# A change to a kernel

A Trainium2 kernel in raw Bass. Each change is traced through the code before it is run; then its result is given, and at the end why.

## The inputs

From the reference program:

~~~python
kernel_name = 'mk_xattn_ffn_d2_seqx_r4_8812b3'
~~~

The reference program's inputs, by name, type and shape:

~~~text
x: float32 [4, 512, 512]
ctx_1024: float32 [4, 512, 256]
L0_xattn_in_proj_w: float32 [512, 256]
L0_xattn_conv_w: float32 [512, 4]
L0_xattn_conv_b: float32 [512]
L0_xattn_x_proj_w: float32 [48, 512]
L0_xattn_dt_proj_w: float32 [512, 16]
L0_xattn_dt_proj_b: float32 [512]
L0_xattn_A_log: float32 [512, 16]
L0_xattn_D: float32 [512]
L0_ffn_router_w: float32 [512, 8]
L0_ffn_gate_w: float32 [8, 512, 512]
L0_ffn_up_w: float32 [8, 512, 512]
L0_ffn_down_w: float32 [8, 512, 512]
L0_ffn_shared_gate_w: float32 [512, 512]
L0_ffn_shared_up_w: float32 [512, 512]
L0_ffn_shared_down_w: float32 [512, 512]
L1_xattn_in_proj_w: float32 [512, 256]
L1_xattn_conv_w: float32 [512, 1, 4]
L1_xattn_conv_b: float32 [512]
L1_xattn_x_proj_w: float32 [48, 512]
L1_xattn_dt_proj_w: float32 [512, 16]
L1_xattn_dt_proj_b: float32 [512]
L1_xattn_A_log: float32 [512, 16]
L1_xattn_D: float32 [512]
L1_ffn_gate_w: float32 [8, 512]
L1_ffn_shared_gate_w: float32 [1, 512]
L1_ffn_shared_gate_up_w: float32 [2816, 512]
L1_ffn_shared_down_w: float32 [512, 1408]
L1_ffn_w13: float32 [8, 704, 512]
L1_ffn_w2: float32 [8, 512, 352]
~~~

## The kernel

This version passes the check below. Parts that the changes do not touch are left out, as marked.

~~~python
from contextlib import ExitStack
import concourse.bass as bass
from concourse import mybir
F32 = mybir.dt.float32
I32 = mybir.dt.int32
U32 = mybir.dt.uint32
ALU = mybir.AluOpType
ACT = mybir.ActivationFunctionType
AX = mybir.AxisListType.X
P = 128
B, L, D = 4, 512, 512
T = B * L // P
# ... lines 13 to 16 left out
DK = D // P
FS = 1408
# ... lines 19 to 27 left out
def at_least(eng, sem, n):
    if not (isinstance(n, int) and n <= 0):
        eng.wait_ge(sem, n)
def in_pairs(eng, n, body, beside=None, count=0):
# ... lines 32 to 48 left out
class Chain:
    def __init__(self, eng, sem, per=0, turn=0, base=0):
        self.eng, self.sem, self.n, self.turn, self.per, self.base = eng, sem, 0, turn, per, base
    def __call__(self, ins):
        self.n += 1
        ins.then_inc(self.sem, 1)
# ... lines 55 to 57 left out
def program(nc, x, ctxT, mix, moe0, moe1, out):
    ctx = ExitStack()
    with ctx:
# ... lines 61 to 73 left out
        Y = sb("Y", [P, T, L])
# ... lines 75 to 80 left out
        W = sb("W", [P, 12 * 512])
# ... lines 82 to 127 left out
        x_in = nc.alloc_semaphore(name="x_in")
# ... lines 129 to 143 left out
        def projections():
# ... lines 145 to 148 left out
            th_done, u_done, xd_done, xds_done = sem("p_th_done"), sem("p_u_done"), sem("p_xd_done"), sem("p_xds_done")
# ... lines 150 to 154 left out
            def sync(sp, mid):
# ... lines 156 to 176 left out
                sp.dma_start(X[:, :, :], x.rearrange("(t p) d -> p t d", p=P)).then_inc(x_in, 16)
                for n, (k, b) in enumerate(ORDER):
                    if k == 1:
                        sp.wait_ge(u_done, (n + 1) * NJ)
                        sp.dma_start(u1_d[b], Y[:, b * NJ:(b + 1) * NJ, :]).then_inc(u_out[b], 16)
                    if n == 2 * B - 1:
                        mid()
# ... lines 184 to 187 left out
            def tensor(pe, mid):
# ... lines 189 to 199 left out
                def x_proj(n, j):
# ... lines 201 to 204 left out
                    pe.wait_ge(u_done, n * NJ + j + 1)
                    nc.tensor.matmul(XD[0:48, :], xprT[k][:, j, :], Y[:, b * NJ + j, :], start=j == 0,
# ... lines 207 to 209 left out
                for n in range(2 * B):
# ... lines 211 to 214 left out
                    if n == B + 1:
                        mid(pe)
# ... lines 217 to 219 left out
            def scalar(act, mid):
# ... lines 221 to 231 left out
                for n, (k, b) in enumerate(ORDER):
                    for j in range(NJ):
# ... lines 234 to 237 left out
                        at_least(act, u_done, n * NJ + j - 1)
# ... lines 239 to 242 left out
                        if j == 1 and n:
                            copy_xd(n - 1)
                        if n == B + 2:
                            mid(j)
                    tanh(n, NJ - 1)
                    if n == B:
                        for i in range(2):
                            act.wait_ge(late_in[i], (64, 48)[i])
                            nc.scalar.activation(An[i][:, :, :], An[i][:, :, :], ACT.Exp).then_inc(expa, 1)
                copy_xd(2 * B - 1)
            def vector(dve, mid):
                for i in range(2):
                    nc.vector.memset(xpad[i][:, 0:3], 0.0).then_inc(pad0, 1)
                link = Chain(dve, chain)
                for k in (1, 0):
                    dve.wait_ge(par_in[k], 48)
                    link(nc.vector.tensor_scalar_mul(cw[k][:, :, :], cw[k][:, :, :], 0.5))
                    link(nc.vector.tensor_scalar_mul(cbias[k][:, :], cbias[k][:, :], 0.5))
                def u_of(n, j):
                    k, b = ORDER[n]
                    dve.wait_ge(th_done, n * NJ + j + 1)
                    if k == 0 and j == 0:
                        dve.wait_ge(u_out[b], 16)
                    nc.vector.scalar_tensor_tensor(Y[:, b * NJ + j, :], cth[j % 2], 1.0, cv[j % 2],
                                                   ALU.add, ALU.mult).then_inc(u_done, 1)
                for n, (k, b) in enumerate(ORDER):
                    for j in range(NJ):
                        dve.wait_ge(tap_done, n * NJ + j + 1)
                        for w in range(1, NTAP):
                            ins = nc.vector.scalar_tensor_tensor(cv[j % 2], xpad[j % 2][:, w:w + L], cw[k][:, j, w:w + 1],
                                                                 cv[j % 2], ALU.mult, ALU.add)
                            if w < NTAP - 1:
                                link(ins)
                            if w == 1 and j:
# ... lines 277 to 283 stand in the diff
            def stats(dve):
                dve.wait_ge(x_in, 16)
                dve_stats(dve, stat_done, mean_done)
            def rstds(pool):
                pool_rstd(pool, mean_done, rstd_done)
            def free(eng, name):
                if name == "sp big":
                    eng.wait_ge(xp_done, 2 * B * NJ)
                if name == "sp W":
                    eng.wait_ge(xd_done, 2 * B * NJ)
                    eng.wait_ge(u_done, 2 * B * NJ)
                if name == "sp rows of layer 1":
                    eng.wait_ge(x1_out, 32 * B)
                    for b in range(B):
                        eng.wait_ge(u_out[b], 16)
                if name == "pe":
                    eng.wait_ge(xds_done, B + 1)
                    eng.wait_ge(late_in[0], 64)
                if name == "act":
                    eng.wait_ge(chain, 4 + 2 * B * NJ * (NTAP - 2) + 2)
                if name == "act gates":
                    eng.wait_ge(rstd_done, 5)
            return sync, tensor, scalar, gpsimd, vector, stats, rstds, free, bc_out
        def scan_stage(side):
            proj_sp, proj_pe, proj_act, proj_pool, proj_dve, stats, rstds, free, bc_out = projections()
            GROUPS = 2 * B * NJ
            B_in, C_in = [sem(f"s_B_in{c}") for c in range(4)], [sem(f"s_C_in{c}") for c in range(4)]
            dt_done, pre_read, t_done, sp_l = sem("s_dt_done"), sem("s_dt_read"), sem("s_exp_done"), sem("s_log_done")
            poly_done, delta_done, du_done = sem("s_poly_done"), sem("s_delta_done"), sem("s_du_done")
            dA_done, dBu_done, scan_done, hC_done = sem("s_dA_done"), sem("s_dBu_done"), sem("s_scan_done"), sem("s_hC_done")
            sum_done, y_done, picked, pool_added, sq_done = (sem("s_" + a) for a in ("sum_done", "y_done", "picked", "pair_added", "square_done"))
            dt1_in, u1_in, zeroed = sem("s_dt1_in"), [sem(f"s_u1_in{b}") for b in range(B)], sem("s_zeroed")
            H, YS = bank[0:4], bank[4]
            hC = [wk(6), wk(7), wk(8), wk(19)]
# ... lines 318 to 341 left out
            def loads(sp):
# ... lines 343 to 349 left out
                def u1(b):
                    side.past(sp, "v_done", (b + 1) * NJ)
                    sp.dma_start(Y[:, b * NJ:(b + 1) * NJ, :], u1_d[b]).then_inc(u1_in[b], 16)
                def first_chunks():
                    free(sp, "sp big")
# ... lines 355 to 358 left out
                free(sp, "sp W")
                side.before("sp", sp)
                for g, i, vb, n in steps():
# ... lines 362 to 369 left out
                    if g == 0 and i == 2:
                        free(sp, "sp rows of layer 1")
# ... lines 372 to 387 left out
            def tensor(pe):
# ... lines 389 to 404 left out
                def first_step(pe):
                    free(pe, "pe")
                    dt_proj(0)
                proj_pe(pe, first_step)
                side.before("pe", pe)
# ... lines 410 to 427 left out
            def scalar(act):
# ... lines 429 to 449 left out
                free(act, "act")
                side.before("act", act)
                for g, i, vb, n in steps():
# ... lines 453 to 460 left out
                    if g == 1 and i == 0:
                        free(act, "act gates")
                    if vb <= B:
                        side.gate("act", act, vb, *divmod(n, NS))
# ... lines 465 to 472 left out
            def pool_du(pool, g):
# ... lines 474 to 476 left out
                nc.gpsimd.tensor_tensor(du[g % 2], delta[g % 2], Y[:, g % (B * NJ), :], ALU.mult).then_inc(du_done, 1)
            def gpsimd(pool):
# ... lines 479 to 482 left out
                side.before("pool", pool)
# ... lines 484 to 522 left out
            def dve_y(dve, g):
                j, k, gy = g % NJ, g // NJ // B, g % (B * NJ)
                dve.wait_ge(sum_done, sums0[g + 1])
                nc.vector.scalar_tensor_tensor(Y[:, gy, :], Y[:, gy, :], dsk[k][:, j:j + 1], YS[:, :],
                                               ALU.mult, ALU.add).then_inc(y_done, 1)
            def vector(dve):
# ... lines 529 to 533 left out
                side.before("dve", dve)
# ... lines 535 to 579 left out
        def wset(k):
            if k == 0:
                return [W[:, 2048 * i:2048 * (i + 1)].rearrange("p (c f) -> p c f", c=DK) for i in range(3)]
            F = moes[k].F
            R = work[:, 8 * 512:8 * 512 + 2 * DK * F + 3 * D]
            return [R[:, 0:DK * F].rearrange("p (c f) -> p c f", c=DK),
                    R[:, DK * F:2 * DK * F].rearrange("p (c f) -> p c f", c=DK),
                    R[:, 2 * DK * F:].rearrange("p (c n) -> p c n", c=3)]
        def route_parts(k, room, count_bank):
# ... lines 589 to 591 left out
            ch, io, pfx, ex = sem(n + "chain"), sem(n + "iota"), sem(n + "prefix"), sem(n + "exp")
# ... lines 593 to 630 left out
            def scalar(act):
                act.wait_ge(ex, 1)
                nc.scalar.activation(exb, exb, ACT.Exp).then_inc(ex, 1)
            def vector(dve):
# ... lines 635 to 663 left out
                V.memset(nt, 0.0).then_inc(ex, 1)
                yield
                dve.wait_ge(pfx, 2)
                dve.wait_ge(ex, 2)
# ... lines 668 to 712 left out
        class Shared:
            START, END, FRAME, PIECES = 15, 51, 14, 64
            ADD, ROUND = (8, 9, 11, 12), (7, 8, 10, 11)
            def __init__(self, w):
                self.w = w
                made_by = {"dve": "zg_done x_done st_done mv_done xn_done h1_done h_done lg_read added",
                           "act": "z_done zt_done xT_done s_done hT_done",
                           "pe": "vtr_done xtr_done g_done u_done lg_done htr_done d_done",
# ... lines 721 to 724 left out
                self.W0 = wset(0)
                self.G, self.U, self.TB = bank[5], bank[6], bank[7]
                self.xn, self.xT, self.sg, self.hT = wk(12), [wk(13), wk(14)], wk(15), wk(16)
                self.zth = self.xn
# ... lines 729 to 731 left out
            def before(self, name, eng):
                for a in self.made_by[name]:
                    eng.sem_inc(self.S[a], 1)
                if name == "sp":
                    eng.dma_start(rw[:, 0:DK * E].rearrange("p (c e) -> p c e", c=DK),
                                  self.w["router"].rearrange("(c p) e -> p c e", p=P)).then_inc(self.w_in, 16)
                    for i, m in enumerate(("shared_gate", "shared_up", "shared_down")):
                        eng.dma_start(self.W0[i], self.w[m].rearrange("(c p) f -> p c f", p=P)).then_inc(self.w_in, 16)
# ... lines 740 to 743 left out
            def step(self, name, eng, b, n):
                last = isinstance(b, int) and b == B
                if name != "act":
                    self.gate(name, eng, b, *divmod(n, NS))
                if isinstance(b, int) and b == 0:
                    return
                t0 = b * NJ - NJ
                run = {"sp": self.sync, "pe": self.tensor, "act": self.scalar, "dve": self.vector, "pool": self.gpsimd}[name]
                run(eng, b, t0, n, [])
                run(eng, b, t0, None, self.pieces(n, last))
            def gate(self, name, eng, b, j, i):
# ... lines 755 to 763 left out
                if name == "act" and i == 5:
                    self.past(eng, "z_done", g + 1)
                    self.past(eng, "zg_done", g)
                    if not first:
                        used = b * NJ - NJ + (j + 1 if j else 0)
                        self.past(eng, "xtr_done", used)
# ... lines 770 to 774 left out
                if name == "pool" and i == 8:
                    eng.wait_ge(self.y_done, g + 1)
                    self.past(eng, "zg_done", g + 1)
                    nc.gpsimd.tensor_tensor(v, v, Y[:, g, :], ALU.mult).then_inc(self.S["v_done"], 1)
            def bn(self, r, X_t):
                nc.vector.bn_stats(bst[:, r % 2, :], X_t).then_inc(self.S["st_done"], 1)
            def vector(self, dve, b, t0, n, at):
                S, past = self.S, self.past
                banks = [self.G, self.U, self.TB, self.G]
# ... lines 784 to 795 left out
                for r, m in at:
# ... lines 797 to 805 left out
                    if done is not None:
                        past(dve, "d_done", t0 + done + 1)
                        nc.vector.tensor_tensor(X[:, t0 + done, :], X[:, t0 + done, :], self.TB[:, :], ALU.add).then_inc(S["added"], 1)
                    if r < NJ:
                        if m == 9:
                            past(dve, "s_done", t0 + r + 1)
                            nc.vector.scalar_tensor_tensor(self.sg, self.sg, 1.0, self.G[:, :], ALU.add, ALU.mult).then_inc(S["h1_done"], 1)
                        if m == 11:
                            past(dve, "h1_done", t0 + r + 1)
                            past(dve, "u_done", t0 + r + 1)
                            nc.vector.scalar_tensor_tensor(self.sg, self.sg, 0.5, self.U[:, :], ALU.mult, ALU.mult).then_inc(S["h_done"], 1)
# ... lines 817 to 819 left out
            def norm(self, dve, b, t0, r):
                self.past(dve, "rstd_done", t0 + r + 1)
                self.past(dve, "xtr_done", t0 + r)
                self.past(dve, "xn_out", (t0 + r) * 16)
                gates = max(r - 1, 0) if not (isinstance(b, int) and b == B) else 0
                self.past(dve, "zg_done", b * NJ + gates)
                nc.vector.tensor_scalar(self.xn, X[:, t0 + r, :], mvr[:, r, 0:1], rstd[:, t0 + r, 0:1],
# ... lines 827 to 844 left out
            def product(self, dst, at, w, c, done):
                ins = nc.tensor.matmul(dst[:, :], at[:, c * P:(c + 1) * P], w[:, c, :], start=c == 0, stop=c == DK - 1)
                if c == DK - 1:
                    ins.then_inc(self.S[done], 1)
            def tensor(self, pe, b, t0, n, at):
                S, past = self.S, self.past
                for r, (dst, free, count) in enumerate(((self.G, "lg_read", 0), (self.U, "hT_done", 0),
                                                        (self.TB, "added", 0), (self.G, "x_done", 1))):
                    if n == self.ROUND[r]:
                        if r == 0:
                            past(pe, "v_done", b * NJ)
                        past(pe, free, t0 + count)
# ... lines 857 to 859 left out
                if n == self.START - 1:
                    past(pe, "xn_done", t0 + 1)
                    past(pe, "x_done", t0 + NJ)
                    self.transpose(self.TB, self.xn, "xtr_done")
                for r, m in at:
                    if m == 0 and r:
                        past(pe, "h_done", t0 + r)
                        self.transpose(self.U, self.sg, "htr_done")
                    if r < NJ:
                        if m == 1:
                            pe.wait_ge(self.w_in, 64)
                            past(pe, "xT_done", t0 + r + 1)
                        if m == 1 and r:
                            past(pe, "lg_read", t0 + r)
                        if 1 <= m <= 4:
                            self.product(self.G, self.xT[r % 2], self.W0[0], m - 1, "g_done")
                        if m == 6 and r:
                            past(pe, "hT_done", t0 + r)
                        if 6 <= m <= 9:
                            self.product(self.U, self.xT[r % 2], self.W0[1], m - 6, "u_done")
                        if m == 11:
                            past(pe, "h1_done", t0 + r + 1)
# ... lines 882 to 885 left out
                    if m == 6 and r < NJ - 1:
                        past(pe, "xn_done", t0 + r + 2)
                        if r > 1:
                            past(pe, "added", t0 + r - 1)
                        self.transpose(self.TB, self.xn, "xtr_done")
                    d0 = 10 if r < NJ else 4
                    if d0 <= m < d0 + DK and r:
                        if m == d0:
                            past(pe, "hT_done", t0 + r)
                            past(pe, "xT_done", t0 + min(r + 2, NJ))
                            past(pe, "added", t0 + r - 1)
                        self.product(self.TB, self.hT, self.W0[2], m - d0, "d_done")
            def scalar(self, act, b, t0, n, at):
                S, past = self.S, self.past
                def copy_xT(r):
                    past(act, "xtr_done", t0 + r + 1)
                    past(act, "lg_done", t0 + max(r - 1, 0))
                    nc.scalar.copy(self.xT[r % 2], self.TB[:, :]).then_inc(S["xT_done"], 1)
                if n == self.START + 1:
                    copy_xT(0)
                for r, m in at:
                    if (m == 5 if r < NJ else m == 2) and r:
                        past(act, "htr_done", t0 + r)
                        past(act, "d_done", t0 + r - 1)
                        nc.scalar.copy(self.hT, self.U[:, :]).then_inc(S["hT_done"], 1)
                    if m == 8 and r < NJ:
                        past(act, "g_done", t0 + r + 1)
                        past(act, "htr_done", t0 + r)
                        nc.scalar.activation(self.sg, self.G[:, :], ACT.Tanh, scale=0.5).then_inc(S["s_done"], 1)
                    if m == 12 and r < NJ - 1:
                        copy_xT(r + 1)
            def sync(self, sp, b, t0, n, at):
                for tile in ([0] if n == self.START - 1 else []) + [r + 1 for r, m in at if m == 6 and r < NJ - 1]:
                    self.past(sp, "xn_done", t0 + tile + 1)
                    sp.dma_start(xn_d[t0 + tile], self.xn).then_inc(self.S["xn_out"], 16)
        class Experts:
            PIECES = 14
            def __init__(self, k, w):
                self.k, self.w, self.N, self.F, self.chunks = k, w, moes[k].tiles, moes[k].F, moes[k].chunks
                names = "xT_done xtr_done g_done s_done h1_done u_done h_done htr_done hT_done d_done yo_done y_out g_in u_in d_in"
                self.S = {a: sem(f"e{k}_" + a) for a in names.split()}
# ... lines 927 to 933 stand in the diff
                self.sg, self.hT, self.yo = wk(at[4]), wk(at[5]), wk(at[6])
                self.d_per = 16 if k == 0 else 32
                if k == 1:
                    self.yo = [Y[:, 3 * NJ + q, :] for q in range(2)]
            def one(self, name, eng, t, m):
# ... lines 939 to 952 stand in the diff
            def load(self, sp, t, dst, name, signal, used=None, count=0):
                e = sp.value_load(eid[0:1, bass.ds(t, 1)], min_val=0, max_val=E - 1)
                if used:
                    at_least(sp, self.S[used], count)
                if self.k == 1 and name == "down":
                    sp.dma_start(dst[:, 0:2, :], self.w["down"][e].rearrange("p (c n) -> p c n", c=2)).then_inc(self.S[signal], 16)
                    sp.dma_start(dst[0:self.F - 2 * P, 2, :], self.w["down_last"][e]).then_inc(self.S[signal], 16)
                else:
                    sp.dma_start(dst, self.w[name][e].rearrange("p (c f) -> p c f", c=DK)).then_inc(self.S[signal], 16)
# ... lines 962 to 968 stand in the diff
                if m == 5 and self.has(t, 1, N) and self.has(t, 0, N):
                    self.load(sp, t + 1, self.wg, "gate", "g_in", "g_done", t + 1)
                if m == 5 and self.has(t, 2, N):
                    sp.wait_ge(S["xtr_done"], t + 1)
                    sp.dma_start(self.xn[q], self.xs[t + 2]).then_inc(self.x_in[q], 16)
                if m == 9 and self.has(t, 1, N) and self.has(t, 0, N):
                    self.load(sp, t + 1, self.wu, "up", "u_in", "u_done", t + 1)
            def transpose_x(self, pe, t, q):
                pe.wait_ge(self.x_in[q], (t - q) * 8 + 16)
                at_least(pe, self.S["yo_done"], t - 2)
                for c in range(DK):
                    last = nc.tensor.transpose(self.TB[:, c * P:(c + 1) * P], self.xn[q][:, c * P:(c + 1) * P], ident[:, :])
                last.then_inc(self.S["xtr_done"], 1)
            def tensor(self, pe, t, q, m):
                S, N = self.S, self.N
                if m == 0 and self.has(t, -1, N):
                    pe.wait_ge(S["h_done"], t)
                    for c, (f0, fn) in enumerate(self.chunks):
                        last = nc.tensor.transpose(self.U[0:fn, c * P:(c + 1) * P], self.sg[:, f0:f0 + fn], ident[:, :])
                    last.then_inc(S["htr_done"], 1)
                if 1 <= m <= 4 and self.has(t, 0, N):
                    if m == 1:
                        pe.wait_ge(S["xT_done"], t + 1)
                        pe.wait_ge(S["g_in"], (t + 1) * 16)
                    c = m - 1
                    ins = nc.tensor.matmul(self.G[:, 0:self.F], self.xT[q][:, c * P:(c + 1) * P], self.wg[:, c, :], start=c == 0, stop=c == DK - 1)
                    if m == 4:
                        ins.then_inc(S["g_done"], 1)
                if m == 5 and self.has(t, 1, N):
                    self.transpose_x(pe, t + 1, 1 - q)
                if 6 <= m <= 9 and self.has(t, 0, N):
                    if m == 6:
                        at_least(pe, S["hT_done"], t)
                        pe.wait_ge(S["u_in"], (t + 1) * 16)
                    c = m - 6
                    ins = nc.tensor.matmul(self.U[:, 0:self.F], self.xT[q][:, c * P:(c + 1) * P], self.wu[:, c, :], start=c == 0, stop=c == DK - 1)
                    if m == 9:
                        ins.then_inc(S["u_done"], 1)
                if 10 <= m < 10 + len(self.chunks) and self.has(t, -1, N):
                    if m == 10:
                        pe.wait_ge(S["hT_done"], t)
                        pe.wait_ge(S["xT_done"], t + 2 if self.has(t, 1, N) else N)
                        at_least(pe, S["yo_done"], t - 1)
# ... lines 1012 to 1018 stand in the diff
            def copy_xT(self, act, t, q):
                act.wait_ge(self.S["xtr_done"], t + 1)
                at_least(act, self.S["u_done"], t - 1)
                nc.scalar.copy(self.xT[q], self.TB[:, :]).then_inc(self.S["xT_done"], 1)
            def scalar(self, act, t, q, m):
                S, N = self.S, self.N
                if m == 3 and self.has(t, -2, N):
                    act.wait_ge(S["d_done"], t - 1)
                    if self.k == 0:
                        at_least(act, S["y_out"], (t - 2) * 16)
                        nc.scalar.copy(self.yo, self.TB[:, :]).then_inc(S["yo_done"], 1)
                    else:
                        if t == 2:
                            act.wait_ge(self.meta_in, 16)
                        if t >= 4:
                            act.wait_ge(self.acc_done, self.acc_turn("expert", t - 4) * 16)
                        nc.scalar.activation(self.yo[q], self.TB[:, :], ACT.Copy,
                                             scale=meta[:, t - 2, 1:2].bitcast(F32)).then_inc(S["yo_done"], 1)
                if m == 5 and self.has(t, -1, N):
                    act.wait_ge(S["htr_done"], t)
                    at_least(act, S["d_done"], t - 1)
                    if self.F == D:
                        nc.scalar.copy(self.hT, self.U[:, :]).then_inc(S["hT_done"], 1)
                    else:
                        nc.scalar.copy(self.hT[:, 0:2 * P], self.U[:, 0:2 * P])
                        nc.scalar.copy(self.hT[0:self.F - 2 * P, 2 * P:3 * P], self.U[0:self.F - 2 * P, 2 * P:3 * P]).then_inc(S["hT_done"], 1)
                if m == 8 and self.has(t, 0, N):
                    at_least(act, S["htr_done"], t)
                    act.wait_ge(S["g_done"], t + 1)
                    nc.scalar.activation(self.sg[:, 0:self.F], self.G[:, 0:self.F], ACT.Tanh, scale=0.5).then_inc(S["s_done"], 1)
                if m == 9 and self.has(t, 1, N):
                    self.copy_xT(act, t + 1, 1 - q)
            def vector(self, dve, t, q, m):
                S, N = self.S, self.N
                if m == 9 and self.has(t, 0, N):
                    dve.wait_ge(S["s_done"], t + 1)
                    sg = self.sg[:, 0:self.F]
                    nc.vector.scalar_tensor_tensor(sg, sg, 1.0, self.G[:, 0:self.F], ALU.add, ALU.mult).then_inc(S["h1_done"], 1)
                if m == 12 and self.has(t, 0, N):
                    dve.wait_ge(S["h1_done"], t + 1)
                    dve.wait_ge(S["u_done"], t + 1)
                    sg = self.sg[:, 0:self.F]
                    nc.vector.scalar_tensor_tensor(sg, sg, 0.5, self.U[:, 0:self.F], ALU.mult, ALU.mult).then_inc(S["h_done"], 1)
        class Beside(Shared):
# ... lines 1063 to 1068 left out
            def __init__(self, w):
                super().__init__(w)
                self.ex = Experts(0, w)
                room = Y[:, 2 * NJ:4 * NJ, :].rearrange("p t l -> p (t l)")
# ... lines 1073 to 1075 left out
                self.routed, self.cleared = sem("t0_routed"), sem("t0_rows_cleared")
# ... lines 1077 to 1079 left out
            def route(self, name, eng, at):
# ... lines 1081 to 1087 left out
                if name == "dve":
# ... lines 1089 to 1093 left out
                    if at == self.ROUTE["dve"][-1]:
                        eng.sem_inc(self.routed, 1)
            def scatter(self, name, eng, t):
                if name == "sp" and 0 <= t < T:
                    if t == 0:
                        self.past(eng, "xn_out", 16 * T)
                        eng.wait_ge(self.routed, 1)
# ... lines 1101 to 1103 left out
                if name == "act" and 0 <= t - 1 < T:
                    t -= 1
                    if t == 0:
                        eng.wait_ge(self.routed, 1)
# ... lines 1108 to 1110 left out
                if name == "pool" and 0 <= t - 2 < T:
                    t -= 2
                    if t == 0:
                        eng.wait_ge(self.routed, 1)
# ... lines 1115 to 1122 left out
            def step(self, name, eng, b, n):
# ... lines 1124 to 1131 left out
                if (b, n) == self.FIRST[name]:
                    if name == "sp":
                        self.room_back(eng)
                        eng.wait_ge(self.routed, 1)
                        self.past(eng, "added", T)
                        self.past(eng, "xn_out", 16 * T)
                    self.ex.before(name, eng)
                k = b * NJ * NS + n - (self.FIRST["pe"][0] * NJ * NS + self.FIRST["pe"][1])
                if k >= 0:
                    for p in range(k * self.RATE, (k + 1) * self.RATE):
                        if p < (self.ex.N + 2) * self.ex.PIECES:
                            self.ex.one(name, eng, *divmod(p, self.ex.PIECES))
            def after(self, name, eng):
# ... lines 1145 to 1147 left out
                for p in range(done, (self.ex.N + 2) * self.ex.PIECES):
                    self.ex.one(name, eng, *divmod(p, self.ex.PIECES))
                if name == "sp":
                    eng.wait_ge(self.ex.S["y_out"], 16 * self.ex.N)
        def stage_ffn1(w):
            NL = E + 1
            NF = FS // P
            SLOTS = [(b, f) for b in range(B) for f in range(NF + NJ)]
            SUB_ = 8
            PER_FRONT, ROUTE, FIRST = 5, 15, 24
            WIDE = ((0, 2), (2, 6), (6, NF))
# ... lines 1159 to 1161 left out
            C = {a: sem("fr_" + a) for a in ("stat_done mean_done root_done z_done tanh_done silu_done v_done "
                                             "vt_done x2_done stat2_done mean2_done rstd_done xn_done xtr_done xT_done lg_done "
# ... lines 1164 to 1166 left out
            g_done, u_done, s_done, h1_done, h_done = (sem("f1_" + a) for a in ("g_done", "u_done", "s_done", "h1_done", "h_done"))
            d_done, added, routed = sem("f1_d_done"), sem("f1_added"), sem("f1_routed")
            ex = Experts(1, w)
            meta_made, meta_clear, meta_out = sem("f1_meta_made"), sem("f1_meta_clear"), sem("f1_meta_out")
            ex.meta_in, ex.acc_done, base_out = sem("f1_meta_in"), sem("f1_accumulated"), sem("f1_base_out")
            o_v = out.rearrange("(t p) d -> t p d", p=P)
            TURNS = []
            for s in range(FIRST, len(SLOTS) + 6):
                if s <= len(SLOTS) and SLOTS[s - 1][1] >= NF:
                    TURNS.append(("shared", SLOTS[s - 1][0] * NJ + SLOTS[s - 1][1] - NF))
                if 0 <= s - FIRST - 2 < ex.N:
# ... lines 1178 to 1180 left out
            ex.acc_turn = acc_turn
            sh_b = [Y[:, 3 * NJ + 2 + q, :] for q in range(2)]
            def xn(t):
# ... lines 1184 to 1186 left out
            xTb = [work[:, 2 * 512:6 * 512]] + [Y[:, 4 * b:4 * b + 4, :].rearrange("p t l -> p (t l)") for b in range(B - 1)]
# ... lines 1188 to 1191 left out
            hT = [W[:, 512 * f:512 * (f + 1)] for f in range(NF)]
# ... lines 1193 to 1199 left out
            def gu(b, f):
                return b * NF + f
            def walk(eng, shared, front, route, name):
                for p in range(PER_FRONT * SUB_):
                    front(0, p)
                for s, (b, f) in enumerate(SLOTS):
                    for u in range(SUB_):
# ... lines 1207 to 1211 left out
                        if s == FIRST and u == 0:
                            ex.before(name, eng)
                        if s >= FIRST:
                            for m in range(u * ex.PIECES // SUB_, (u + 1) * ex.PIECES // SUB_):
                                ex.one(name, eng, s - FIRST, m)
                for u in range(SUB_):
                    shared(len(SLOTS), B, 0, u)
                for t in range(len(SLOTS) - FIRST, ex.N + 2):
                    for m in range(ex.PIECES):
                        ex.one(name, eng, t, m)
            with nc.Block() as block:
                @block.sync
                def _(sp):
                    def keep(t):
                        sp.wait_ge(C["xn_done"], t + 1)
                        sp.dma_start(xn_d[t], xn(t)).then_inc(xn_out[t % 2], 16)
                    sp.dma_start(rw[:, 0:DK * NL].rearrange("p (c e) -> p c e", c=DK),
                                 w["router"].rearrange("(c p) e -> p c e", p=P)).then_inc(r_in, 16)
                    src = w["shared_gate_up"].rearrange("(c p) f -> p c f", p=P)
                    for c, (lo, hi) in enumerate(WIDE):
                        for o in (0, FS):
                            sp.dma_start(sgu[:, :, o + lo * P:o + hi * P], src[:, :, o + lo * P:o + hi * P]).then_inc(w_in[c], 16)
                    sp.dma_start(sdw, w["shared_down"].rearrange("(c p) n -> p c n", p=P)).then_inc(dw_in, 16)
                    for t in range(T):
                        keep(t)
                        if t >= NJ:
                            sp.dma_start(o_v[t], X[:, t, :]).then_inc(base_out, 16)
                    sp.wait_ge(meta_made, 2)
                    sp.dma_start(meta_d.rearrange("(p t) m -> p t m", p=P), meta[:, :, :]).then_inc(meta_clear, 16)
                    for t in range(NJ):
                        sp.wait_ge(added, t + 1)
                        sp.dma_start(o_v[t], X[:, t, :]).then_inc(base_out, 16)
                    for t in range(T):
                        if t >= 6:
                            sp.wait_ge(sc_out[t % 6], t // 6 * 32)
                        if t < 2:
                            sp.wait_ge(xn_out[t], T // 2 * 16)
# ... lines 1249 to 1263 stand in the diff
                    for t in range(ex.N // 2 * 2 - 2, ex.N + 2):
                        tile(t, t % 2)
                    sp.wait_ge(ex.acc_done, 16 * len(TURNS))
                @block.gpsimd
                def _(pool):
                    def gather(t):
                        at_least(pool, ga_in[t % 4], t // 4 * 16)
                        nc.gpsimd.indirect_dma_start(
                            out=X[:, t, :], out_offset=None, in_=ys_d[0][:, :],
                            in_offset=bass.IndirectOffsetOnAxis(ap=slot[:, 0, t:t + 1].bitcast(U32), axis=0),
                            compute_op=ALU.add).then_inc(ga_in[t % 4], 16)
                    def front(b, p):
                        t0 = b * NJ
                        if b == 0 and p < NJ:
                            gather(p)
                        if b < B - 1 and 8 <= p < 8 + NJ:
                            gather(t0 + NJ + p - 8)
                        if p == 7:
                            pool.wait_ge(C["mean_done"], t0 + NJ)
                            nc.gpsimd.tensor_tensor(ve, mvz[:, :, 1], powers[:, 0:1].broadcast_to([P, NJ]), ALU.add).then_inc(C["root_done"], 1)
                            pool.wait_ge(C["root_done"], 3 * b + 1)
                            nc.gpsimd.tensor_tensor(ve, ve, powers[:, 1:2].broadcast_to([P, NJ]), ALU.pow).then_inc(C["root_done"], 1)
                            pool.wait_ge(C["root_done"], 3 * b + 2)
                            nc.gpsimd.tensor_tensor(rzh, ve, powers[:, 2:3].broadcast_to([P, NJ]), ALU.mult).then_inc(C["root_done"], 1)
                        for r in range(NJ):
                            if p == 17 + 2 * r:
                                t = t0 + r
                                pool.wait_ge(C["mean2_done"], t + 1)
                                nc.gpsimd.tensor_tensor(ve2[:, r:r + 1], mvr[:, r, 1:2], powers[:, 0:1], ALU.add).then_inc(C["rstd_done"], 1)
                                pool.wait_ge(C["rstd_done"], 2 * t + 1)
                                nc.gpsimd.tensor_tensor(rstd[:, t, 0:1], ve2[:, r:r + 1], powers[:, 1:2], ALU.pow).then_inc(C["rstd_done"], 1)
                    for b in range(B):
                        for p in range(PER_FRONT * SUB_):
# ... lines 1297 to 1299 left out
                    nc.gpsimd.iota(meta[:, :, :], pattern=[[0, 2 * ex.N]], base=1 << 20, channel_multiplier=0).then_inc(meta_made, 1)
                    nc.gpsimd.iota(mrow[:, :, :, 0:1].rearrange("p t c m -> p t (c m)"), pattern=[[P, T], [0, 2]], base=0,
                                   channel_multiplier=1).then_inc(meta_made, 1)
                    for t in range(T):
                        pool.wait_ge(row_in[t % 6], (t // 6 + 1) * 16)
                        if t == 0:
                            pool.wait_ge(routed, 1)
# ... lines 1307 to 1312 left out
                    pool.wait_ge(routed, 2)
# ... lines 1314 to 1319 left out
                    pool.dma_start(meta[:, :, :], meta_d.rearrange("(p t) m -> p t m", p=P)).then_inc(ex.meta_in, 16)
                    pool.wait_ge(base_out, 16 * T)
                    for n, (kind, t) in enumerate(TURNS):
                        at_least(pool, ex.acc_done, n * 16)
                        if kind == "shared":
                            pool.wait_ge(added, t + 1)
                            pool.dma_start(o_v[t], sh_b[t % 2], accum_op=ALU.add).then_inc(ex.acc_done, 16)
                        else:
                            pool.wait_ge(ex.S["yo_done"], t + 1)
                            if t == 0:
                                pool.wait_ge(ex.meta_in, 16)
                            nc.gpsimd.indirect_dma_start(
                                out=out, out_offset=bass.IndirectOffsetOnAxis(ap=meta[:, t, 0:1].bitcast(U32), axis=0),
                                in_=ex.yo[t % 2], in_offset=None, bounds_check=T * P - 1, oob_is_err=False,
                                compute_op=ALU.add).then_inc(ex.acc_done, 16)
                @block.vector
                def _(dve):
                    V = nc.vector
                    def front(b, p):
                        t0 = b * NJ
                        for r in range(NJ):
# ... lines 1341 to 1354 left out
                            if p == 12 + r // 2:
                                dve.wait_ge(C["silu_done"], t + 1)
                                V.tensor_tensor(v[r], v[r], Y[:, t, :], ALU.mult).then_inc(C["v_done"], 1)
# ... lines 1358 to 1366 left out
                            if p == 19 + 2 * r:
                                dve.wait_ge(C["rstd_done"], 2 * t + 2)
                                if b:
                                    dve.wait_ge(C["xtr_done"], t - 1)
                                    dve.wait_ge(xn_out[t % 2], t // 2 * 16)
                                V.tensor_scalar(xn(t), X_t, mvr[:, r, 0:1], rstd[:, t, 0:1], ALU.subtract, ALU.mult).then_inc(C["xn_done"], 1)
# ... lines 1373 to 1388 left out
                    def shared(s, b, f, u):
                        if s and u == 1:
                            b1, f1 = SLOTS[s - 1]
                            if f1 < NF:
                                n = gu(b1, f1)
                                dve.wait_ge(h1_done, n + 1)
                                dve.wait_ge(u_done, n + 1)
                                V.scalar_tensor_tensor(hT[f1], sg[n % 2], 0.5, pair(b1, f1)[1][:, :], ALU.mult, ALU.mult).then_inc(h_done, 1)
                            else:
                                t = b1 * NJ + f1 - NF
                                dve.wait_ge(d_done, t + 1)
                                dve.wait_ge(C["sig_done"], b1 + 1)
                                if b1 == 0:
                                    V.scalar_tensor_tensor(X[:, t, :], down_bank(b1, f1 - NF)[:, :], wgt[:, 2, t:t + 1], X[:, t, :],
                                                           ALU.mult, ALU.add).then_inc(added, 1)
                                else:
                                    if t >= NJ + 2:
                                        dve.wait_ge(ex.acc_done, acc_turn("shared", t - 2) * 16)
                                    V.tensor_scalar(sh_b[t % 2], down_bank(b1, f1 - NF)[:, :], wgt[:, 2, t:t + 1], None,
                                                    ALU.mult).then_inc(added, 1)
                        if u == 6 and s < len(SLOTS) and f < NF:
                            n = gu(b, f)
                            dve.wait_ge(s_done, n + 1)
                            V.scalar_tensor_tensor(sg[n % 2], sg[n % 2], 1.0, pair(b, f)[0][:, :], ALU.add, ALU.mult).then_inc(h1_done, 1)
                    def route(i, u):
                        if i == 0 and u == 0:
                            dve.wait_ge(C["lg_read"], B)
                        if i * SUB_ + u in at:
                            u8 = at.index(i * SUB_ + u)
                            next(runs)
                            if u8 >= 4:
                                dve.sem_inc(routed, 1)
# ... lines 1421 to 1424 left out
                def _(act):
                    def front(b, p):
                        t0 = b * NJ
                        for r in range(NJ):
# ... lines 1429 to 1432 left out
                            if p == 21 + 2 * r:
                                act.wait_ge(C["xtr_done"], t + 1)
                                nc.scalar.copy(xTb[b][:, :, r * P:(r + 1) * P], front_bank(b, r)[:, :].rearrange("p (c l) -> p c l", c=DK)).then_inc(C["xT_done"], 1)
# ... lines 1436 to 1443 left out
                    def shared(s, b, f, u):
                        if u == 5 and s < len(SLOTS) and f < NF:
                            n = gu(b, f)
                            act.wait_ge(g_done, n + 1)
                            at_least(act, h_done, n - 1)
                            if n < 2:
                                act.wait_ge(xn_out[n], 32)
                            nc.scalar.activation(sg[n % 2], pair(b, f)[0][:, :], ACT.Tanh, scale=0.5).then_inc(s_done, 1)
# ... lines 1452 to 1456 left out
                def _(pe):
                    def logits(b, r):
                        t = b * NJ + r
                        pe.wait_ge(C["xT_done"], t + 1)
# ... lines 1461 to 1466 left out
                    def front(b, p):
                        t0 = b * NJ
                        for r in range(NJ):
# ... lines 1470 to 1476 left out
                            if p == 20 + 2 * r:
                                pe.wait_ge(C["xn_done"], t + 1)
                                if b:
                                    pe.wait_ge(C["xT_done"], t)
                                for c in range(DK):
                                    last = nc.tensor.transpose(front_bank(b, r)[:, c * P:(c + 1) * P], xn(t)[:, c * P:(c + 1) * P], ident[:, :])
                                last.then_inc(C["xtr_done"], 1)
# ... lines 1484 to 1487 left out
                    def shared(s, b, f, u):
                        if s == len(SLOTS):
                            return
                        if f < NF:
                            n = gu(b, f)
                            dst, c = pair(b, f)[u // DK], u % DK
                            if u == 0:
                                if f == 0:
                                    pe.wait_ge(C["xT_done"], (b + 1) * NJ)
# ... lines 1497 to 1499 left out
                                at_least(pe, h_done, n - 1)
                            if b == 0 and u == 0 and f in [lo for lo, hi in WIDE]:
                                pe.wait_ge(w_in[[lo for lo, hi in WIDE].index(f)], 32)
                            ins = nc.tensor.matmul(dst[:, :], sgu[:, c, u // DK * FS + f * P:u // DK * FS + (f + 1) * P], xTb[b][:, c, :],
                                                   start=c == 0, stop=c == DK - 1)
                            if c == DK - 1:
                                ins.then_inc((g_done, u_done)[u // DK], 1)
                        else:
                            r = f - NF
                            t = b * NJ + r
                            if u == 0:
                                pe.wait_ge(h_done, gu(b, NF - 1))
                                if t == 0:
                                    pe.wait_ge(dw_in, 16)
                            for c in ((0, 1), (2, 3), (4, 5), (6,), (7,), (8,), (9,), (10,))[u]:
                                if c == NF - 1 and r == 0:
                                    pe.wait_ge(h_done, gu(b, NF - 1) + 1)
                                ins = nc.tensor.matmul(down_bank(b, r)[:, :], hT[c][:, r * P:(r + 1) * P], sdw[:, c, :], start=c == 0, stop=c == NF - 1)
                            if u == SUB_ - 1:
                                ins.then_inc(d_done, 1)
# ... lines 1520 to 1528 left out
def kernel(**inputs):
# ... lines 1530 to 1560 left out
    moe0 = {
        "router": give("router0", a["L0_ffn_router_w"]), "gate": give("gate0", by_partition(a["L0_ffn_gate_w"])),
        "up": give("up0", by_partition(a["L0_ffn_up_w"])), "down": give("down0", by_partition(a["L0_ffn_down_w"])),
# ... lines 1564 to 1567 left out
    F = w13.shape[2] // 2
    w2 = a["L1_ffn_w2"].transpose(0, 2, 1)
    moe1 = {
        "router": give("router1", np.concatenate([a["L1_ffn_gate_w"], a["L1_ffn_shared_gate_w"]]).T),
        "gate": give("gate1", by_partition(w13[:, :, :F])), "up": give("up1", by_partition(w13[:, :, F:])),
        "down": give("down1", by_partition(w2[:, :256])), "down_last": give("down_last1", w2[:, 256:]),
# ... lines 1574 to 1580 left out
~~~

## The check

Each version is built for the chip and then run in the instruction-level simulator with its race detector on. The run must end, and the outputs must be finite and agree with the reference within bounds. A version can fail by a data race, a semaphore race, a deadlock, NaN or inf, wrong values, a read of memory that it has not written, or a refusal by the build. The simulator fills memory that was never written with NaN and refuses most reads of bytes that still belong to an earlier tile.

## Change 1, to the kernel above

~~~diff
--- before.py
+++ after.py
@@ -277,7 +277,8 @@
                                 u_of(n, j - 1)
                         ins.then_inc(conv_done, 1)
                     u_of(n, NJ - 1)
-                mid(dve)
+                    if n == 2 * B - 2:
+                        mid(dve)
                 dve.wait_ge(expa, 2)
                 for k in range(2):
                     link(nc.vector.tensor_scalar_mul(An[k][:, :, :], An[k][:, :, :], -1.0))
@@ -927,7 +928,8 @@
                 self.x_in = [sem(f"e{k}_x_in{q}") for q in range(2)]
                 self.xs = xs_d[k].rearrange("(t p) d -> t p d", p=P)
                 self.ys = ys_d[k].rearrange("(t p) d -> t p d", p=P)
-                self.wg, self.wu, self.wd = wset(k)
+                self.wg, self.wu, down = wset(k)
+                self.wd = [down, down if k == 0 else Y[:, 0:3, :]]
                 self.G, self.U, self.TB = bank[5], bank[6], bank[7]
                 at = (12, 13, 14, 15, 16, 17, 18) if k == 0 else (0, 1, 2, 3, 4, 5, 17)
                 self.xn, self.xT = [wk(at[0]), wk(at[1])], [wk(at[2]), wk(at[3])]
@@ -939,14 +941,18 @@
                 {"sp": self.sync, "pe": self.tensor, "act": self.scalar, "dve": self.vector}[name](eng, t, t % 2, m)
             def before(self, name, eng):
                 if name == "sp":
-                    for q in range(2):
-                        eng.dma_start(self.xn[q], self.xs[q]).then_inc(self.x_in[q], 16)
-                    self.load(eng, 0, self.wg, "gate", "g_in")
-                    self.load(eng, 0, self.wu, "up", "u_in")
+                    self.rows_in(eng)
+                    self.first_weights(eng)
                 if name == "pe":
                     self.transpose_x(eng, 0, 0)
                 if name == "act":
                     self.copy_xT(eng, 0, 0)
+            def rows_in(self, sp):
+                for q in range(2):
+                    sp.dma_start(self.xn[q], self.xs[q]).then_inc(self.x_in[q], 16)
+            def first_weights(self, sp):
+                self.load(sp, 0, self.wg, "gate", "g_in")
+                self.load(sp, 0, self.wu, "up", "u_in")
             @staticmethod
             def has(t, d, n):
                 return not isinstance(t, int) or 0 <= t + d < n
@@ -962,7 +968,8 @@
             def sync(self, sp, t, q, m):
                 S, N = self.S, self.N
                 if m == 0 and self.has(t, -1, N):
-                    self.load(sp, t - 1, self.wd, "down", "d_in", "d_done", t - 1)
+                    free = t - 1 if self.k == 0 else t - 2
+                    self.load(sp, t - 1, self.wd[1 - q], "down", "d_in", "d_done" if self.k == 0 or not isinstance(t, int) or t > 2 else None, free)
                 if m == 5 and self.has(t, -2, N) and self.k == 0:
                     sp.wait_ge(S["yo_done"], t - 1)
                     sp.dma_start(self.ys[t - 2], self.yo).then_inc(S["y_out"], 16)
@@ -1012,7 +1019,7 @@
                         pe.wait_ge(S["d_in"], t * self.d_per)
                     c = m - 10
                     fn = self.chunks[c][1]
-                    ins = nc.tensor.matmul(self.TB[:, :], self.hT[0:fn, c * P:(c + 1) * P], self.wd[0:fn, c, :], start=c == 0,
+                    ins = nc.tensor.matmul(self.TB[:, :], self.hT[0:fn, c * P:(c + 1) * P], self.wd[1 - q][0:fn, c, :], start=c == 0,
                                            stop=c == len(self.chunks) - 1)
                     if c == len(self.chunks) - 1:
                         ins.then_inc(S["d_done"], 1)
@@ -1249,15 +1256,18 @@
                         if t == 0:
                             sp.wait_ge(C["vt_done"], T)
                         sp.dma_start(rows[t % 6], xn_d[t]).then_inc(row_in[t % 6], 16)
+                    sp.wait_ge(routed, 2)
+                    ex.first_weights(sp)
                     for q in range(6):
                         sp.wait_ge(sc_out[q], len(range(q, T, 6)) * 32)
-                    sp.wait_ge(routed, 2)
-                    ex.before("sp", sp)
+                    ex.rows_in(sp)
                     def tile(t, q):
                         for m in range(ex.PIECES):
                             ex.sync(sp, t, q, m)
                     for t in range(2):
                         tile(t, t)
+                    sp.wait_ge(g_done, 2 * NF)
+                    sp.wait_ge(u_done, 2 * NF)
                     with sp.Fori(1, ex.N // 2 - 1) as i:
                         for q in range(2):
                             tile(i * 2 + q, q)
~~~

### Trace

1. The hunks, in order.
 - Projections, DVE: `mid(dve)` moves from after the n loop to the end of trip n = 2B-2 = 6.
 - `Experts.__init__`: `self.wd` becomes a list. For k = 0 it is the same buffer twice. For k = 1 it is the old buffer and `Y[:, 0:3, :]`.
 - `before` is split into `rows_in` (xn, x_in) and `first_weights` (wg, wu, g_in, u_in).
 - `Experts.sync`, m = 0: the down load goes to `wd[1 - q]`. For k = 1 its wait on d_done drops from t-1 to t-2, with no wait for a Python t up to 2.
 - `Experts.tensor`, m >= 10: the down matmul reads `wd[1 - q]`.
 - Layer 1 SP: the first weights load before the sc_out waits, and two waits for 2*NF (f1 g_done, u_done) stand before the Fori.

2. Moved `mid(dve)`. Could DVE now wait for something that needs its own trip n = 7? Before mid, DVE has finished `u_of(6, 3)`, which needs th_done for (6, 3). ACT issues that `tanh(n, NJ - 1)` after its own `mid(j)` calls of n = B + 2 = 6, so those calls were already issued. PE's mid stands at n = 5. The body of the DVE mid (lines 529 to 533) is left out, so its buffers and waits cannot be compared with cv, cth and xpad of n = 7. Nothing printed shows a fault.

3. Shape of the new operand. NJ = D / P = 4 and T = 16. `Y` is [P, 16, 512], so `Y[:, 0:3, :]` is [P, 3, 512], matching the old `(c n)` view with c = 3 and D = 512. The DMAs fill `dst[:, 0:2, :]` and `dst[0:F-2P, 2, :]`. The matmul reads `[0:fn, c, :]`, whose last chunk has the same F-2P rows. It is an SBUF moving operand at partition 0, 512 columns wide. No unwritten row is read and no new space is taken.

4. Who else owns Y rows 0 to 2 in this stage? `xTb` gives block 1 `Y[:, 0:4, :]`, read by the shared gate and up products of b = 1. `yo` is rows 12 and 13, `sh_b` rows 14 and 15. Is the block 1 read finished before the first load into Y? Parity: t = 1 has q = 1, so `wd[0]`; t = 2 has q = 0, so `wd[1]`, which is Y. The two waits stand after tile(0) and tile(1), before t = 2. In this scope g_done and u_done are the f1 semaphores. With gu(b, f) = 11b + f, the value 22 means that every gate and up product of b = 0 and b = 1 has completed. The logits are covered as well, since `routed` was reached after lg_read of all blocks. This overlap closes.

5. Can those two waits deadlock? Value 22 arrives in slot 25, f = 10 of b = 1. FIRST = 24, so PE runs expert t = 0 in slot 24 and t = 1 in slot 25. In slot 25 it needs down weights of tile 0 (issued at SP t = 1, m = 0), x rows of tile 2 (SP t = 0, m = 5), and gate and up of tile 1 (SP t = 0). All are issued before the waits. It ends.

6. Earlier `first_weights`. The eid read still stands behind `routed` >= 2. `wg` and `wu` begin at work slot 8. Whether `rows` or a late front buffer shares that room depends on lines left out, so no finding rests on it.

7. Reuse of each down buffer. At step t, tile t-1 is loaded into `wd[(t-1) % 2]`, last read by tile t-3. The matmul of tile j brings d_done to j+1, so tile t-3 gives t-2, which is `free`. At t = 2 the runtime value is 0, harmless since Y has no earlier expert user. At t = 3 it is 1, so tile 0 is finished before tile 2 overwrites `wd[0]`. At a later t = 8 it is 6, so tile 5 is finished before tile 7 enters `wd[1]`. Python t in the tail exceeds 2 and uses the same rule. PE at step t reads tile t-1 from `wd[1 - q]`, the same parity. The buffer rule is right.

8. The arrival count. Does d_in still identify which load landed? For k = 1 each load adds 16 twice, and PE waits `pe.wait_ge(S["d_in"], t * self.d_per)`, that is 32t, for tile t-1. There is one d_in for both buffers, while x_in has one semaphore per parity. Before the change, the load at step t waited for d_done >= t-1, so the PE had already passed its wait for the previous load; only one load was pending. That ordering is now gone unless another SP wait supplies it.

9. First pair: load of tile 0 (t = 1), then tile 1 (t = 2). SP stops between them at f1 u_done >= 22. PE makes that count at u = 7 of slot 25. Expert pieces at u = 6 are m = 10 and 11, so PE passed `d_in >= 32` before it. This pair is ordered.

10. Next pair: load of tile 1 at t = 2, load of tile 2 at t = 3. Between them SP waits for expert g_done >= 3, xtr_done >= 3 and u_done >= 3, then d_done >= 1. PE produces g_done 3 at step 2, m = 4; xtr_done 3 at m = 5; u_done 3 at m = 9. The wait `d_in >= 64` for tile 1 stands at m = 10, after all of them. d_done >= 1 belongs to tile 0, at step 1. Hence SP may issue tile 2's two DMAs while both DMAs of tile 1 are unfinished.

11. Consequence in numbers. d_in is 32 after tile 0. Tile 1's two DMAs may together have added only 16, and early engine completions of tile 2's two may add 16 more. The total is 64, so PE can start on `Y[:, 0:3, :]` while a DMA of tile 1 is still writing. Could the common SP queue order the increments? The Trainium skill, on DMA engines, says completion is not FIFO per issuing engine, and warns that two DMAs in flight sharing one semaphore can satisfy a wait early, asking for one semaphore per in-flight slot. The suspicion stands.

12. Middle trip, t = 8: load of tile 7 waits for d_done >= 6, and u_done >= 8 from the preceding SP step comes from PE step 7, m = 9. PE's wait of 224 for tile 6 is at step 7, m = 10. The same gap repeats. In the tail, t = N still follows g_done and u_done waits of step N-1, which precede m = 10, so it repeats there too.

13. Weighing. The new Y access is guarded against block 1 and against its previous expert tile. The fault is the shared arrival semaphore: from tile 1 on, the increments of two loads can meet one wait, and no printed line orders them. Early reads of down weights would be its consequence; the ambiguous wait is the root and what the race detector should meet first. Left-out lines around mid and rows remain secondary. The forecast is a semaphore race on the layer 1 d_in.

Verdict before the run: it fails with a semaphore race (chance of passing: 8 in 100).

### Result

The version failed with a semaphore race.

~~~text
SemaphoreRace: SP (I-12487) increments semaphore 165:e1_d_in from 64 to 80 and is not ordered after PE (I-15552)'s wait for it >= 64, which can be met by SP (I-12419) (incremented it to 48), SP (I-12424) (incremented it to 64) and also by SP (I-12424) (incremented it to 64) and this update: on hardware the wait may pass after either.
~~~

## Trying a fix

Step 10 of the trace found this fault: SP's I-12487, raising `e1_d_in` from 64 to 80, is tile 2's first load, unordered against PE's wait for 64 on tile 1. Each down buffer needs its own arrival semaphore, with counts to match.

~~~diff
--- before.py
+++ after.py
@@ -924,5 +924,5 @@
             def __init__(self, k, w):
                 self.k, self.w, self.N, self.F, self.chunks = k, w, moes[k].tiles, moes[k].F, moes[k].chunks
-                names = "xT_done xtr_done g_done s_done h1_done u_done h_done htr_done hT_done d_done yo_done y_out g_in u_in d_in"
+                names = "xT_done xtr_done g_done s_done h1_done u_done h_done htr_done hT_done d_done yo_done y_out g_in u_in d_in0 d_in1"
                 self.S = {a: sem(f"e{k}_" + a) for a in names.split()}
                 self.x_in = [sem(f"e{k}_x_in{q}") for q in range(2)]
@@ -970,5 +970,5 @@
                 if m == 0 and self.has(t, -1, N):
                     free = t - 1 if self.k == 0 else t - 2
-                    self.load(sp, t - 1, self.wd[1 - q], "down", "d_in", "d_done" if self.k == 0 or not isinstance(t, int) or t > 2 else None, free)
+                    self.load(sp, t - 1, self.wd[1 - q], "down", f"d_in{1 - q}", "d_done" if self.k == 0 or not isinstance(t, int) or t > 2 else None, free)
                 if m == 5 and self.has(t, -2, N) and self.k == 0:
                     sp.wait_ge(S["yo_done"], t - 1)
@@ -1017,5 +1017,5 @@
                         pe.wait_ge(S["xT_done"], t + 2 if self.has(t, 1, N) else N)
                         at_least(pe, S["yo_done"], t - 1)
-                        pe.wait_ge(S["d_in"], t * self.d_per)
+                        pe.wait_ge(S[f"d_in{1 - q}"], (t + q) * (self.d_per // 2))
                     c = m - 10
                     fn = self.chunks[c][1]
~~~

Layer 1 PE waits become 32 at t = 1 and 2, then 64 at t = 3 and 4. A later load on the same semaphore follows `d_done` of that buffer's previous tile, so PE has passed the earlier wait. Layer 0 counts halve consistently. Each `Experts` object takes one more semaphore; 165 leaves likely room below 256. A left-out use of `d_in`, or reuse hidden behind the early gate and up loads, remains the main risk. Chance of passing: 87 in 100.

The patched version passed the check.

The run confirms that separate arrival counts close the race at no cost to the second down buffer or its earlier load; no chip ran the patched version. Layer 0 also gets two semaphores, which it did not need: it keeps one buffer, and its load still waits for `d_done` >= t - 1. The moved `mid(dve)` and the early `first_weights` passed with the rest, and no run tested either alone.

## Why change 1 failed

Before the change, the load of tile t-1 waited for d_done >= t-1. PE reaches that count with tile t-2's matmul, after its arrival wait for that tile, so one load at most was pending on the count. The waits for g_done, xtr_done and u_done do not supply this order.

The message reports that the increment is not ordered after the wait. The deciding rule comes from the Trainium skill's DMA page: completion is not FIFO per issuing engine, and two DMAs in flight sharing one semaphore can satisfy a wait for a partial count early. By that page a chip could multiply weights still landing; not run.

The trace in hindsight. Steps 8 to 11 decided it, naming the semaphore, the wait for 64 and the first bad pair. Step 10 errs in "xtr_done 3 at m = 5" of step 2: `before` transposes tile 0, so tile 2 and count 3 come at step 1. Step 12 errs in "t = N still follows g_done and u_done waits of step N-1": `has(t, 1, N)` is false at t = N-1, so SP's last such waits are in step N-2. The gap remains there, since the load at t = N needs only d_done >= N-2. Steps 2 and 6 rested on left-out lines; the patched version keeps both the moved `mid(dve)` and the early `first_weights` and passes the simulator check.

To carry over. When a load gains a second buffer and its reuse wait is relaxed by one tile, check whether the old wait also kept the next load's increments behind the consumer's arrival wait; if it did and no other wait does, either give each buffer its own arrival semaphore, or order the next load after the consumer's wait or after the arrivals which that wait counts.
